# A change to a kernel

A Trainium2 kernel in raw Bass. Each change is traced through the code before it is run; then its result is given, and at the end why.

## The inputs

From the reference program:

~~~python
kernel_name = 'mk_early_fusion_embed_d1_tok_img768_r4_2b1ecd'
~~~

The reference program's inputs, by name, type and shape:

~~~text
x: float32 [64, 3, 224, 224]
x_txt: int32 [64, 32]
L0_tok_ln_gamma: float32 [3840]
L0_tok_ln_beta: float32 [3840]
L0_tok_W: float32 [3840, 192]
L0_tok_b: float32 [192]
L0_txt_tok_table: float32 [50257, 192]
L0_txt_pos_table: float32 [16, 192]
L0_txt_carry_W: float32 [192, 192]
L0_attn_Wqkv_w: float32 [576, 192]
L0_attn_Wqkv_b: float32 [576]
L0_attn_Wproj_w: float32 [192, 192]
L0_attn_Wproj_b: float32 [192]
L0_ffn_w1: float32 [768, 192]
L0_ffn_g1: float32 [192]
L0_ffn_w2: float32 [192, 768]
L0_ffn_g2: float32 [768]
~~~

## The kernel

This version passes the check below. Parts that the changes do not touch are left out, as marked.

~~~python
from contextlib import ExitStack
import concourse.bass as bass
from concourse import mybir
F32 = mybir.dt.float32
BF16 = mybir.dt.bfloat16
F16 = mybir.dt.float16
I32 = mybir.dt.int32
ALU = mybir.AluOpType
ACT = mybir.ActivationFunctionType
AX_X = mybir.AxisListType.X
IMAGES, CH, SIDE, PATCH = 64, 3, 224, 16
GRID = SIDE // PATCH
IMG_TOK, TXT_TOK, DIM = GRID * GRID, 32, 192
TOK = IMG_TOK + TXT_TOK
SHIFTS = 5
PATCH_DIM = PATCH * PATCH * SHIFTS * CH
HEADS, HD = 12, 16
# ... lines 18 to 20 left out
TA = ROWS_A * GRID
TBI = IMG_TOK - TA
TB = TOK - TA
HALF = DIM // 2
GROUPS, PER = 3, 4
OFFS = PATCH // 2 + 1
LO, HI = CH * (PATCH + 2), 64 + CH * (PATCH + 2)
SK = TOK + TB
NCH = HIDDEN // 128
# ... lines 30 to 36 left out
MULT = 2 * OFFS
C_F32 = 128 + 128 + MULT + 128 + 1
PAIR = 2
STEPS = HEADS // PAIR
Q_SPAN = 32768.0
C_SEL = GROUPS * TB
C_MASK = C_SEL + TOK
DENS = GROUPS * TOK
SPREAD = 18
def build(nc, x, x_txt, gamma, beta, tok_w, tok_b, table, pos, carry, qkv_w, qkv_b,
          proj_w, proj_b, w1, g1, w2, g2, cf, cb, out):
    ctx = ExitStack()
    with ctx:
        def sb(name, shape, dt=F32):
            return ctx.enter_context(nc.sbuf_tensor(name, shape, dt))
        def sem(name):
            return ctx.enter_context(nc.semaphore(name))
# ... lines 54 to 56 left out
        w_eff = sb("w_eff", [128, OFFS, DIM + 1])
        xsq = sb("xsq", [128, OFFS, IMG_TOK])
# ... lines 59 to 63 left out
        mult, mult_root = consts[:, 256:256 + OFFS], consts[:, 256 + OFFS:256 + MULT]
        rev = consts[0:BASE, 256 + MULT:384 + MULT]
        low_rows = consts[:, 384 + MULT:C_F32]
# ... lines 67 to 73 stand in the diff
        ones = sb("ones", [128, 128])
        front_st = sb("front_st", [128, 16])
        ln_st = sb("ln_st", [128, 32])
        tok_t = sb("tok_t", [128, 2, DIM])
# ... lines 78 to 84 stand in the diff
        q_lo = [sb(f"q_lo{i}", [128, GROUPS, TOK], F16) for i in range(2)]
        q_mix = [sb(f"q_mix{i}", [128, GROUPS, TOK], F16) for i in range(2)]
# ... lines 87 to 94 stand in the diff
        den_rows = nc.dram_tensor("den_rows", (PER * SPREAD, DENS // SPREAD), F32, kind="Internal").ap()
        g1_b = sb("g1_b", [128, DIM])
        g2_b = sb("g2_b", [128, HIDDEN])
        w1t = sb("w1t", [128, 2, HIDDEN], F16)
        w2t = sb("w2t", [128, NCH, DIM], F16)
        isw = sb("isw", [128, 10])
        colsum = sb("colsum", [128, 3])
# ... lines 102 to 106 left out
        def part(base, lo, n):
            return base[:, lo:lo + n]
# ... lines 109 to 112 left out
        wnat = part(h_all, 15744, 30 * DIM).rearrange("p (k d) -> p k d", d=DIM)
        w1n = part(h_all, 21504, NCH * DIM)
        w2n = part(h_all, 22656, 2 * HIDDEN)
# ... lines 116 to 130 stand in the diff
        wrnd = part(xpix[1][:, :], 1344, 1536)
        probs_f = probs[:, :, :, :].rearrange("p a b c -> p (a b c)")
        N_G = IMAGES * TXT_TOK // 128
        gath = part(probs_f, 0, N_G * DIM).rearrange("p (g d) -> p g d", d=DIM)
        wpn = part(probs_f, N_G * DIM, 2 * GROUPS * 128).rearrange("p (c g k) -> p c g k", c=2, g=GROUPS)
# ... lines 136 to 144 left out
        ps = ctx.enter_context(nc.psum_tensor("ps", [128, 8, 512], F32))
        ps_tok = [ps[:, 0, 0:DIM + 1], ps[:, 0, 256:256 + DIM + 1]]
        ps_stat = ps[:, 0, 200:202]
        ps_q = ps[:, 2:4, :].rearrange("p b (s k) -> p (b s) k", s=2)[:, 0:GROUPS, 0:TOK]
        ps_o = ps_q
        def bank16(b, n, dt):
            return ps[:, b, 0:n // 2].bitcast(dt)
# ... lines 152 to 187 left out
        s_q = sem("queries_high_ready")
        s_mix = sem("queries_mixed")
        s_lo = sem("queries_low_ready")
        s_den = sem("denominators_spread")
        s_rc = sem("denominators_inverted")
        s_row = sem("inverses_stored")
        s_sh = sem("inverses_broadcast")
        s_v = sem("values_copied")
        s_s1 = sem("max_scores_ready")
        s_mx = sem("maxima_ready")
        s_mt = sem("maxima_transposed")
        s_aux = sem("mask_and_maxima_copied")
        s_s2 = sem("scores_ready")
        s_p = sem("probabilities_ready")
        s_causal = sem("later_keys_cleared")
        s_o = sem("attended_ready")
        s_oc = sem("attended_copied")
        s_at = sem("attended_normalised")
        s_z = sem("projection_ready")
        s_h2 = sem("attention_added")
# ... lines 208 to 222 left out
        f_out = sem("rows_stored")
        f_vc = sem("vector_chain_ffn")
        s_apart = {eng: sem(f"waits_apart_{name}") for eng, name in ((nc.vector, "vector"), (nc.gpsimd, "pool"))}
# ... lines 226 to 238 stand in the diff
        def apart(eng):
            eng.sem_inc(s_apart[eng], 1)
        def hcols(n, tile):
            return bass.ds(n * (2 * DIM) + tile * DIM, DIM)
        @block.sync
        def _(sp):
# ... lines 245 to 273 left out
            with nc.allow_non_contiguous_dma("position rows, once"):
# ... lines 275 to 281 left out
            for c in range(2):
                rows = slice(c * HALF, (c + 1) * HALF)
                sp.dma_start(smallw[0:HALF, c, :], carry[rows, :]).then_inc(s_setw, 16)
                sp.dma_start(smallw[0:HALF, 2 + c, :], qkv_w[rows, :]).then_inc(s_setw, 16)
                sp.dma_start(smallw[0:HALF, 4 + c, :], proj_w[rows, :]).then_inc(s_setw, 16)
                sp.dma_start(w2n[0:HALF, c * HIDDEN:(c + 1) * HIDDEN], w2[rows, :]).then_inc(s_ffw, 16)
            sp.dma_start(rowb[0:1, 0:DIM], tok_b.rearrange("(a d) -> a d", a=1)).then_inc(s_setw, 16)
            sp.dma_start(posn[0:BASE, :], pos).then_inc(s_setw, 16)
            sp.dma_start(g1_b[:, :], g1.partition_broadcast(128)).then_inc(s_setw, 16)
            sp.dma_start(g2_b[:, :], g2.partition_broadcast(128)).then_inc(s_setw, 16)
            sp.wait_ge(s_zero, 5)
            sp.dma_start(bias_q[HALF:HALF + 1, :], qkv_b[0:DIM].rearrange("(a d) -> a d", a=1)).then_inc(s_setw, 16)
            for g in range(GROUPS):
                lo = PER * HD * g
                sp.dma_start(wq_pad[HALF:HALF + 1, 0, g, :].rearrange("p (j d) -> p j d", j=PER)[:, :, 0:HD],
                             qkv_b[lo:lo + PER * HD].rearrange("(a j d) -> a j d", a=1, j=PER)).then_inc(s_setw, 16)
# ... lines 298 to 301 left out
            def load_pixels(n, par):
                buf = xpix[par][:, :].rearrange("p (h w) -> p h w", h=GRID)
                rows = x[bass.ds(n, 1)].rearrange("a c (h i) w -> (a c) i h w", i=PATCH)
                for first, col in ((0, 0), (64, 1)):
                    for c in range(CH):
                        sp.dma_start(buf[first + PATCH * c:first + PATCH * (c + 1), :, 0:SIDE - col],
                                     rows[c][:, :, col:]).then_inc(s_x[par], 16)
                    sp.dma_start(buf[first + 48:first + 51, 1:GRID, 0:SIDE - col],
                                 rows[:, PATCH - 1, 0:GRID - 1, col:]).then_inc(s_x[par], 16)
                    sp.dma_start(buf[first + 51:first + 54, 0:GRID - 1, 0:SIDE - col],
                                 rows[:, 0, 1:GRID, col:]).then_inc(s_x[par], 16)
# ... lines 313 to 318 left out
            sp.wait_ge(s_pad, 4)
            load_pixels(1, 1)
            def next_pixels(m, par):
# ... lines 322 to 348 stand in the diff
            step_images(1, 0)
            with sp.Fori(1, PAIRS - 3) as t:
                for par in range(2):
# ... lines 352 to 358 stand in the diff
                    sp.dma_start(out[bass.ds(n, 1), lo:hi, :].rearrange("a t d -> (a t) d"),
                                 y[0:hi - lo, tile, :]).then_inc(f_out, 16)
            sp.wait_ge(f_out, 32 * IMAGES)
# ... lines 362 to 364 left out
        def _(pool):
# ... lines 366 to 374 left out
            def sides(m, par, count):
                pool.wait_ge(s_x[par], 16 * XDMA * count)
                edge = [t.rearrange("p (h w) -> p h w", h=GRID) for t in (side[par][:, :], xpix[par][:, :])]
                src = edge[1][:, :, PATCH - 1:SIDE - 1:PATCH]
                after(pool, s_lrstd, m - 1)
                apart(pool)
                nc.gpsimd.tensor_copy(edge[0][0:LO, :, 1:GRID], src[0:LO]).then_inc(s_side, 1)
                pool.wait_ge(s_side, 2 * m + 1)
                apart(pool)
                nc.gpsimd.tensor_copy(edge[0][64:HI, :, 0:GRID - 1], src[64:HI]).then_inc(s_side, 1)
                pool.wait_ge(s_side, 2 * m + 2)
            def add_squares(m):
                pool.wait_ge(s_sq, m + 1)
                after(pool, s_stat, m)
                for k, (out_, a, b) in enumerate(((xsq[0:HI, 0:4, :], xsq[0:HI, 0:4, :], xsq[0:HI, 4:8, :]),
# ... lines 390 to 392 left out
                    nc.gpsimd.tensor_tensor(out_, a, b, ALU.add).then_inc(s_ssq, 1)
# ... lines 394 to 403 left out
            def clear_later(n, g):
                for e in range(2):
                    pool.wait_ge(s_p, STEPS * n + 2 * g + e + 1)
# ... lines 407 to 417 left out
            def step_images(n, par, count, old=True, newer=True, newest=True):
                if newer:
                    patch_roots(n + 2)
                if old:
                    clear_later(n, 0)
                if newest:
                    sides(n + 3, par, count)
                if old:
                    clear_later(n, 1)
                if newer:
                    norm_roots(n + 2)
                if old:
                    clear_later(n, 2)
                if newest:
                    add_squares(n + 3)
# ... lines 433 to 474 left out
        def _(dve):
# ... lines 476 to 548 left out
            for src, P, n, k, dst in ((w1n, 128, NCH * DIM, 2, wq16_1), (w2n, HALF, 2 * HIDDEN, 3, wq16_2)):
                step(V.tensor_scalar(wrnd[0:P, 0:n], src[0:P], isw[0:P, k:k + 1], 1.0, ALU.mult, ALU.min))
                step(V.tensor_scalar(wrnd[0:P, 0:n], wrnd[0:P, 0:n], -1.0, MAGIC32, ALU.max, ALU.add))
# ... lines 552 to 555 left out
            step(V.tensor_copy(carryT[0:HALF], ps[0:HALF, 2, 0:2 * DIM].rearrange("p (c k) -> p c k", c=2)))
            dve.wait_ge(s_tset, 3)
            tq = ps[0:HALF, 3, 0:2 * DIM].rearrange("p (c k) -> p c k", c=2)
            step(V.tensor_copy(fold[:, :], consts[:, 128:128 + PER * HD]))
            for c in range(2):
                step(V.tensor_scalar(wq_pad[0:HALF, c].rearrange("p g (j e d) -> p (g j) e d", j=PER, e=2),
                                     tq[:, c, :].rearrange("p (h d) -> p h d", d=HD).unsqueeze(2)
                                     .to_broadcast([HALF, HEADS, 2, HD]), isw[0:HALF, 6:7], None, ALU.mult))
            dve.wait_ge(s_tset, 4)
            step(V.tensor_copy(wp_pad[:, 0:2, :], ps[:, 4, 0:2 * DIM].rearrange("p (g k) -> p g k", g=2)))
            step(V.tensor_copy(wp_pad[:, 2, :], ps[:, 5, 0:DIM]))
# ... lines 567 to 574 left out
            step(V.tensor_copy(cs[:, :], ps[:, 2, 0:DIM]))
            dve.wait_ge(s_beta, 1)
            step(V.tensor_tensor(rowb[0:1, 0:DIM], ps[0:1, 5, 256:256 + DIM], rowb[0:1, 0:DIM], ALU.add))
            dve.wait_ge(s_tset, 8)
            step(V.tensor_copy(posr, ps[:, 4, 0:DIM]))
            dve.wait_ge(s_gath, 16 * N_G)
            step(V.tensor_tensor(gath, gath, posr.unsqueeze(1).to_broadcast([128, N_G, DIM]), ALU.add))
            dve.wait_ge(s_tset, 9)
            step(V.tensor_copy(bw[:, :], ps[:, 5, 0:DIM]))
            bias = wq_pad[HALF:HALF + 1, 0].rearrange("p g (j e d) -> p (g j) e d", j=PER, e=2)
            for e in (1, 0):
                step(V.tensor_scalar(bias[:, :, e, :], bias[:, :, 0, :], isw[HALF:HALF + 1, 6:7], None, ALU.mult))
            assert steps[0] == V_SETUP, steps[0]
            links = [0, None]
            def link(ins):
# ... lines 590 to 596 stand in the diff
                    V.tensor_scalar(front_st[0:P, tile:tile + 1], ps_tok[tile][0:P, DIM:DIM + 1],
                                    -1.0 / PATCH_DIM, None, ALU.mult)
                    last = V.tensor_scalar(front_st[0:P, 2 + tile:3 + tile], ps_stat[0:P, tile:tile + 1],
                                           1.0 / PATCH_DIM, EPS_LN, ALU.mult, ALU.add)
                last.then_inc(s_statrd, 1)
                dve.wait_ge(s_statrd, m + 1)
                link(V.tensor_tensor(front_st[:, 4:6], front_st[:, 0:2], front_st[:, 0:2], ALU.mult))
                link(V.tensor_tensor(front_st[:, 4:6], front_st[:, 2:4], front_st[:, 4:6], ALU.subtract))
                V.tensor_scalar(front_st[:, 6:8], front_st[:, 4:6], EPS_LN, None, ALU.max).then_inc(s_fvar, 1)
                for tile, P in enumerate((TA, TBI)):
                    last = V.scalar_tensor_tensor(tok_t[0:P, tile, :], cs[0:P, :], front_st[0:P, tile:tile + 1],
                                                  ps_tok[tile][0:P, 0:DIM], ALU.mult, ALU.add)
                last.then_inc(s_tokrd, 1)
                sums_read()
                dve.wait_ge(s_tokrd, m + 1)
                dve.wait_ge(s_frstd, m + 1)
                for tile, P in enumerate((TA, TBI)):
# ... lines 614 to 620 stand in the diff
                link(last)
                apart(dve)
                for tile, P in enumerate((TA, TB)):
                    last = V.bn_aggr(ln_st[0:P, 12 + 2 * tile:14 + 2 * tile], ln_st[0:P, 6 * tile:6 * tile + 6])
                link(last)
                V.tensor_scalar(ln_st[:, 16:18], ln_st[:, 13:16:2], EPS_LN, None, ALU.add).then_inc(s_lvar, 1)
                before_norm()
                dve.wait_ge(s_lrstd, m + 1)
                after(dve, s_xt, m)
                for tile, P in enumerate((TA, TB)):
                    last = V.tensor_scalar(xn[0:P, tile, :], h_all[0:P, hcols(m, tile)],
                                           ln_st[0:P, 12 + 2 * tile:13 + 2 * tile],
                                           ln_st[0:P, 18 + tile:19 + tile], ALU.subtract, ALU.mult)
                last.then_inc(s_xn, 1)
                assert links[0] == V_FRONT, links[0]
            def split_queries(m, b):
                dve.wait_ge(s_q, m + 1)
                V.scalar_tensor_tensor(q_mix[b][:, :, :], q_hi[b][:, :, :], low_rows, ps_q, ALU.mult,
# ... lines 639 to 665 stand in the diff
                    rows = h_all[0:P, hcols(n, tile)]
                    last = V.tensor_tensor(rows, ps[0:P, 1, tile * 256:tile * 256 + DIM], rows, ALU.add)
                last.then_inc(s_h2, 1)
# ... lines 669 to 700 stand in the diff
            step_images(IMAGES - 4, 1)
            step_images(IMAGES - 3, 0)
# ... lines 703 to 708 stand in the diff
                flinks[0] += 1
                ins.then_inc(f_vc, 1)
                dve.wait_ge(f_vc, flinks[1] + flinks[0])
            def ffn_step(i, b, new=True, mid=True, last_=True, skipped=0):
                m, j, st = i + 1, i - 1, ff_st[:, b, :]
                flinks[:] = [0, (i + 1) * F_LINKS - skipped]
                if new or mid:
                    after(dve, f_g, 2 * i)
                    after(dve, f_q2, i - 2)
                if new:
# ... lines 719 to 726 left out
                    ins = V.tensor_scalar(st[:, 16:18], st[:, 13:16:2], 1.0 + EPS_RMS, EPS_LN * EPS_RMS,
                                          ALU.mult, ALU.add)
                if mid:
                    dve.wait_ge(f_ssq, 2 * j + 2)
                    ins = V.tensor_scalar(st[:, 18:20], gel_sum[:, 1 - b, :], 1.0 / HIDDEN, EPS_RMS, ALU.mult,
                                          ALU.add)
                if new or mid:
                    ins.then_inc(f_var, 1)
                if new:
                    for tile, P in enumerate((TA, TB)):
                        ins = V.scalar_tensor_tensor(v1[0:P, tile, :], h_all[0:P, hcols(m, tile)],
                                                     st[0:P, 12 + 2 * tile:13 + 2 * tile], g1_b[0:P, :],
                                                     ALU.subtract, ALU.mult)
# ... lines 740 to 743 left out
                if last_:
                    o = i - 3
                    dve.wait_ge(f_m2, o + 1)
                    after(dve, f_out, 32 * o)
                    for tile, P in enumerate((TA, TB)):
                        end = V.scalar_tensor_tensor(y[0:P, tile, :], ps[0:P, 1, tile * 256:tile * 256 + DIM],
                                                     st[0:P, 42 + tile:43 + tile], h_all[0:P, hcols(o, tile)],
                                                     ALU.mult, ALU.add)
                    end.then_inc(f_y, 1)
# ... lines 753 to 757 left out
                if new or mid:
# ... lines 759 to 764 left out
                    V.scalar_tensor_tensor(st[:, 36:40], st[:, 32:36], 127.0, st[:, 20:24],
                                           ALU.mult, ALU.mult).then_inc(f_sc, 1)
                if new:
# ... lines 768 to 770 left out
                    for tile, P in enumerate((TA, TB)):
                        ins = V.tensor_scalar(q1[0:P, tile, :], v1[0:P, tile, :], st[0:P, 36 + tile:37 + tile],
                                              MAGIC16, ALU.mult, ALU.add)
                    ins.then_inc(f_q1, 1)
            dve.wait_ge(s_h2, IMAGES)
# ... lines 776 to 780 left out
            with dve.Fori(2, PAIRS - 1) as t:
# ... lines 782 to 789 left out
        def _(act):
            A = nc.scalar.activation
            def edge_squares(m, par, count):
                act.wait_ge(s_x[par], 16 * XDMA * count)
                after(act, s_ssq, 4 * m)
                act.wait_ge(s_side, 2 * (m + 1))
                pixels = xpix[par][0:HI, :].rearrange("p (t m e) -> p e m t", m=8, e=2)[:, 0]
                for o in (0, 7):
                    A(xsq[0:HI, o, :], pixels[:, o, :], ACT.Square, scale=mult_root[0:HI, o:o + 1])
                A(xsq[0:HI, 8, :], side[par][0:HI, :], ACT.Square, scale=mult_root[0:HI, 8:9])
            def inner_squares(m, par):
                pixels = xpix[par][0:HI, :].rearrange("p (t m e) -> p e m t", m=8, e=2)[:, 0]
                A(xsq[0:HI, 1:7, :], pixels[:, 1:7, :], ACT.Square, scale=mult_root[0:HI, 1:2]).then_inc(s_sq, 1)
            def exps(n, g):
                act.wait_ge(s_s2, GROUPS * n + g + 1)
                after(act, s_o, GROUPS * n)
                for e in range(2):
                    A(probs[0:TB, g, 2 * e:2 * e + 2, :], ps[0:TB, 4 + 2 * e:6 + 2 * e, 0:SK], ACT.Exp,
                      scale=isw[0:TB, 7:8]).then_inc(s_p, 1)
            def copy_turned(m):
                act.wait_ge(s_xt, m + 1)
# ... lines 811 to 820 stand in the diff
            def copy_values(m):
                act.wait_ge(s_vp, m + 1)
                after(act, s_o, GROUPS * m)
                A(vaug[0:TB, :, :, 0:HD],
                  ps[0:TB, 1, :].rearrange("p (t d) -> p t d", t=2)[:, :, 0:DIM]
                  .rearrange("p t (h d) -> p t h d", d=HD), ACT.Copy, scale=isw[0:TB, 8:9]).then_inc(s_v, 1)
            def copy_maxima(m):
                act.wait_ge(s_mt, m + 1)
                after(act, s_s2, GROUPS * m)
                A(aux[:, :], bank16(1, SK, BF16), ACT.Copy).then_inc(s_aux, 1)
            def step_images(n, b, par, count, old=True, new=True, newer=True, newest=True):
                if old:
                    exps(n, 0)
                if new:
                    high_queries(n + 1, b)
                if old:
# ... lines 837 to 851 stand in the diff
            act.wait_ge(s_gam, 16 * N_GAM)
            for s in (1, 2):
                act.wait_ge(s_wsrc[s], 16 * W_LOADS[s])
                for j in range(PATCH):
                    last = A(wraw[s][0:CH * PATCH, j, :], wraw[s][0:CH * PATCH, j, :], ACT.Copy,
# ... lines 857 to 860 left out
            spare = ps[:, 1:4, :].rearrange("p b k -> p (b k)")
            A(spare[:, 0:NCH * DIM], w1n, ACT.Abs, accum_out=colsum[:, 0:1]).then_inc(s_abs, 1)
            act.wait_ge(s_abs, 1)
            A(spare[0:HALF, 0:2 * HIDDEN], w2n[0:HALF], ACT.Abs, accum_out=colsum[0:HALF, 1:2]).then_inc(s_abs, 1)
            act.wait_ge(s_vset, V_SETUP)
            edge_squares(0, 0, 1)
            inner_squares(0, 0)
            step_images(-2, 1, 1, 1, old=False, new=False)
            step_images(-1, 0, 0, 2, old=False)
            step_images(0, 1, 1, 2)
            step_images(1, 0, 0, 3)
            with act.Fori(1, PAIRS - 2) as t:
                for par in range(2):
                    step_images(2 * t + par, 1 - par, 1 - par, t + 2 + par)
            step_images(IMAGES - 4, 1, 1, PAIRS)
            step_images(IMAGES - 3, 0, 0, None, newest=False)
            step_images(IMAGES - 2, 1, 1, None, newer=False, newest=False)
            step_images(IMAGES - 1, 0, 0, None, new=False, newer=False, newest=False)
            def quantise(i, b, tile):
                P = (TA, TB)[tile]
                if tile == 0:
                    act.wait_ge(f_sc, i + 2)
                    after(act, f_t2, i - 1)
                ins = A(q2[0:P, tile, :], v2[0:P, 1 - b, tile, :], ACT.Copy, bias=MAGIC16,
# ... lines 885 to 887 left out
            def ffn_step(i, b, new=True, mid=True):
                m, j = i + 1, i - 1
                if new:
                    act.wait_ge(f_t1, m + 1)
                    after(act, f_m1, 2 * m)
                    for tile, P in enumerate((TA, TB)):
                        src = bank16(0, 4 * TB, F16).rearrange("p (t c k) -> p t c k", t=2, c=2)
# ... lines 895 to 906 left out
                if mid:
                    act.wait_ge(f_t2, j + 1)
                    after(act, f_m2, j)
                    for tile, P in enumerate((TA, TB)):
                        src = bank16(6 + tile, NCH * TB, F16).rearrange("p (c k) -> p c k", c=NCH)
# ... lines 912 to 919 left out
            act.wait_ge(s_h2, IMAGES)
# ... lines 921 to 932 left out
        def _(pe):
            MM, TR = nc.tensor.matmul, nc.tensor.transpose
            def patches(m, par, count, first, end):
                if first == 0:
                    pe.wait_ge(s_x[par], 16 * XDMA * count)
                    pe.wait_ge(s_side, 2 * (m + 1))
                    after(pe, s_tokrd, m)
                for i in range(first, end):
                    tile, o = i // OFFS, i % OFFS
                    lo, P = ((0, TA), (TA, TBI))[tile]
                    if o < 8:
                        src = xpix[par][0:HI, :].rearrange("p (t k) -> p t k", k=PATCH)[:, lo:lo + P, 2 * o]
                    else:
                        src = side[par][0:HI, lo:lo + P]
                    last = MM(ps_tok[tile][0:P, :], src, w_eff[0:HI, o, :], start=(o == 0), stop=(o == OFFS - 1))
                if end == 2 * OFFS:
                    last.then_inc(s_front, 1)
# ... lines 950 to 955 left out
            MM(ps[:, 7, 0:3], ones[:, :], colsum[:, :], start=True, stop=True).then_inc(s_tset, 1)
# ... lines 957 to 962 left out
            for g in range(GROUPS):
                for r in range(2):
                    lo = (g % 2) * DIM + r * HALF
                    last = TR(ps[:, 4 + g // 2, lo:lo + HALF], wpn[0:HALF, r, g, :], ident[0:HALF, 0:HALF])
            last.then_inc(s_tset, 1)
            pe.wait_ge(s_weff, 1)
            patches(0, 0, 1, 0, 2 * OFFS)
# ... lines 970 to 977 left out
            for k in range(NCH):
                dst = bank16(6 + k // 3, 3 * DIM, F16)
                for r in range(2):
                    lo = (k % 3) * DIM + r * HALF
                    last = TR(dst[:, lo:lo + HALF], wq16_2[0:HALF, r, 128 * k:128 * k + 128],
# ... lines 983 to 985 left out
            for m in range(OFFS):
                last = MM(ps[:, 2, 0:DIM], ones[0:HI, :], w_eff[0:HI, m, 0:DIM], start=(m == 0), stop=(m == OFFS - 1))
            last.then_inc(s_tset, 1)
            pe.wait_ge(s_vset, READY2 + 6)
            for c in range(2):
                MM(ps[:, 4, 0:DIM], posTr[0:HALF, c, :], carryT[0:HALF, c, :], start=(c == 0), stop=False)
            MM(ps[:, 4, 0:DIM], rev, posn[0:BASE, :], start=False, stop=True).then_inc(s_tset, 1)
            pe.wait_ge(s_vset, READY2 + 12)
            MM(ps[:, 5, 0:DIM], ones[0:1, :], rowb[0:1, 0:DIM], start=True, stop=True).then_inc(s_tset, 1)
            pe.wait_ge(s_vset, V_SETUP)
            def square_turn(m):
                pe.wait_ge(s_ssq, 4 * (m + 1))
                for tile, (lo, P) in enumerate(((0, TA), (TA, TBI))):
                    last = MM(ps_stat[0:P, tile:tile + 1], ssq_sb[0:HI, lo:lo + P], ones[0:HI, 0:1],
                              start=True, stop=True)
# ... lines 1001 to 1007 stand in the diff
                        last = TR(ps[0:HALF, 1, lo:lo + P], xn[0:P, tile, c * HALF:(c + 1) * HALF], ident[0:P, 0:P])
                last.then_inc(s_xt, 1)
            def queries(n):
                pe.wait_ge(s_xts, n + 1)
                after(pe, s_oc, OCS * (n - 1))
                for g in range(GROUPS):
                    for c in range(2):
                        K = HALF + 1 - c
                        last = MM(ps_q[:, g, :], wq_pad[0:K, c, g, :],
                                  xnT[0:K, c, :], start=(c == 0), stop=(c == 1))
                last.then_inc(s_qp, 1)
            def token_values(n, b, newer):
                pe.wait_ge(s_mix, n + 1)
# ... lines 1021 to 1027 stand in the diff
                        last = MM(ps[0:TB, 1, at:at + PER * HD], q_mix[b][:, g, lo:lo + TB], fold[:, :],
# ... lines 1029 to 1046 stand in the diff
                pe.wait_ge(s_mx, MXR * (n + 1))
                pe.wait_ge(s_v, n + 1)
                dst = bank16(1, SK, BF16)
                for lo, P, t in ((0, TB, 1), (TB, TA, 0), (TOK, TB, 1)):
                    last = TR(dst[:, lo:lo + P], nmax[0:P, t, :], ident_b[0:P, 0:P])
                last.then_inc(s_mt, 1)
            def scores(n, b, g):
# ... lines 1054 to 1056 left out
                else:
                    pe.wait_ge(s_p, STEPS * n + 2 * g)
                for j in range(PER):
                    rows = slice(32 * j, 32 * j + 32)
                    MM(ps[0:TB, 4 + j, 0:SK], sel[rows, g, :], aux[rows, :], start=True, stop=False,
                       skip_group_check=True)
                for lo, hi, at in ((0, TOK, TB), (TA, TOK, 0)):
                    for part_ in (q_hi[b], q_lo[b]):
                        for j in range(PER):
                            rows = slice(32 * j, 32 * j + 32)
                            last = MM(ps[0:TB, 4 + j, at:at + hi - lo], part_[rows, g, lo:lo + TB],
                                      q_mix[b][rows, g, lo:hi], start=False, stop=(part_ is q_lo[b] and lo > 0),
                                      skip_group_check=True)
                last.then_inc(s_s2, 1)
            def values(n, g, new):
                pe.wait_ge(s_causal, STEPS * n + 2 * g + 2)
                if g == 0 and new:
                    pe.wait_ge(s_lo, n + 2)
                for tile, (lo, K, at, end) in enumerate(((0, TA, TB, SK), (TA, TB, 0, TB))):
                    for j in range(PER):
                        last = MM(ps_o[32 * j:32 * j + 32, g, lo:TOK], vaug[0:K, tile, PER * g + j, :],
                                  probs[0:K, g, j, at:end], start=(tile == 0), stop=(tile == 1),
                                  skip_group_check=True)
                last.then_inc(s_o, 1)
            def project(n):
                pe.wait_ge(s_at, n + 1)
                for tile, (lo, P) in enumerate(((0, TA), (TA, TB))):
                    for g in range(GROUPS):
# ... lines 1085 to 1131 stand in the diff
            step_images(IMAGES - 4, 1, 1, PAIRS)
            step_images(IMAGES - 3, 0, 0, None, newest=False)
# ... lines 1134 to 1139 stand in the diff
                dst = bank16(0, 4 * TB, F16).rearrange("p (t c k) -> p t c k", t=2, c=2)
                for tile, P in enumerate((TA, TB)):
                    for c in range(2):
# ... lines 1143 to 1145 left out
            def ffn_first(n):
                pe.wait_ge(f_t1s, n + 1)
                for tile, P in enumerate((TA, TB)):
                    if tile == 0:
                        after(pe, f_g, 2 * n)
                    for half in range(2):
                        for c in range(2):
                            last = MM(ps[0:P, 2 + 2 * tile + half, 0:HIDDEN // 2], q1T[0:HALF, tile, c, 0:P],
                                      w1t[0:HALF, c, half * (HIDDEN // 2):(half + 1) * (HIDDEN // 2)],
                                      start=(c == 0), stop=(c == 1))
                    last.then_inc(f_m1, 1)
            def turn_second(n):
                pe.wait_ge(f_q2, n + 1)
                after(pe, f_t2s, n)
# ... lines 1160 to 1164 left out
            def ffn_second(n):
                pe.wait_ge(f_t2s, n + 1)
                after(pe, f_y, n)
                for tile, P in enumerate((TA, TB)):
                    for c in range(NCH):
                        last = MM(ps[0:P, 1, tile * 256:tile * 256 + DIM], q2T[:, tile, c, 0:P], w2t[:, c, :],
# ... lines 1171 to 1181 left out
            pe.wait_ge(s_h2, IMAGES)
# ... lines 1183 to 1194 left out
def shape_constants():
# ... lines 1196 to 1201 left out
    count = np.zeros((LO, 18), np.float32)
# ... lines 1203 to 1209 left out
    mult = np.zeros((128, OFFS), np.float32)
# ... lines 1211 to 1239 left out
        args.append(nc.dram_tensor(name, a.shape, F32, kind="ExternalInput").ap())
# ... lines 1241 to 1244 left out
~~~

## The check

Each version is built for the chip and then run in the instruction-level simulator with its race detector on. The run must end, and the outputs must be finite and agree with the reference within bounds. A version can fail by a data race, a semaphore race, a deadlock, NaN or inf, wrong values, a read of memory that it has not written, or a refusal by the build. The simulator fills memory that was never written with NaN and refuses most reads of bytes that still belong to an earlier tile. The race detector takes semaphore waits and drains, with what follows from them, as order. Queue order serves between TensorE's matmuls and transposes, except in the row-tile case below; on another engine it does not order a compute instruction's write after an earlier compute instruction's read, whatever the distance. It also counts as data races, when nothing orders them, two engines on one PSUM bank and 32-partition quadrant, reads included; two matmuls from different row tiles of one tiling mode into one bank and quadrant; and two Pool instructions in which different Q7 cores both read or both write the same 16 partitions, the cores being counted from each operand's start partition. A wait on an engine's compute instruction covers its earlier compute instructions. Most reads of SBUF or PSUM bytes last written under another tensor's name are refused, padding included.

## Change 1, to the kernel above

~~~diff
--- before.py
+++ after.py
@@ -67,7 +67,7 @@
         maskc = sb("maskc", [128, C_MASK], BF16)
         sel = maskc[:, 0:C_SEL].rearrange("p (g k) -> p g k", g=GROUPS)
         ahead = maskc[:, C_SEL:C_MASK]
-        masked = sb("masked", [128, HEADS, TOK], BF16)
+        masked = sb("masked", [128, 2, 4 * TOK], BF16)
         nmax = sb("nmax", [128, 2, 128], BF16)
         ident_b = sb("ident_b", [128, 128], BF16)
         ident_h = sb("ident_h", [128, 128], F16)
@@ -78,7 +78,6 @@
         xn = sb("xn", [128, 2, DIM])
         xnT = sb("xnT", [128, 2, TOK])
         wq_pad = sb("wq_pad", [128, 2, GROUPS, 128])
-        bias_q = sb("bias_q", [128, DIM])
         fold = sb("fold", [128, PER * HD], F16)
         wp_pad = sb("wp_pad", [128, GROUPS, DIM])
         q_hi = [sb(f"q_hi{i}", [128, GROUPS, TOK], F16) for i in range(2)]
@@ -87,8 +86,8 @@
         vaug = sb("vaug", [128, 2, HEADS, 32])
         aux = sb("aux", [128, SK], BF16)
         probs = sb("probs", [128, GROUPS, PER, SK])
-        o_sb = sb("o_sb", [128, GROUPS, TOK])
-        rden = sb("rden", [128, GROUPS, TOK])
+        o_sb = [sb(f"o_sb{i}", [128, GROUPS, TOK]) for i in range(2)]
+        rden = [sb(f"rden{i}", [128, GROUPS, TOK]) for i in range(2)]
         aT = sb("aT", [128, GROUPS, TOK])
         den = sb("den", [PER * SPREAD, DENS // SPREAD])
         den_inv = sb("den_inv", [PER * SPREAD, DENS // SPREAD])
@@ -116,15 +115,16 @@
         xsq_f = xsq[:, :, :].rearrange("p o t -> p (o t)")
         smallw = part(xsq_f, 0, 6 * DIM).rearrange("p (k d) -> p k d", d=DIM)
         carryT = part(xsq_f, 1152, 2 * DIM).rearrange("p (c k) -> p c k", c=2)
-        o_f = o_sb[:, :, :].rearrange("p g k -> p (g k)")
+        o_f = o_sb[0][:, :, :].rearrange("p g k -> p (g k)")
         gam_s = part(o_f, 0, 80).rearrange("p (s j) -> p s j", s=SHIFTS)
         beta_n = part(o_f, 80, 30)
         posn = part(o_f, 110, DIM)
         posT = part(o_f, 302, 4).rearrange("p (c k) -> p c k", c=2)
         posTr = part(o_f, 306, 256).rearrange("p (c k) -> p c k", c=2)
-        rden_f = rden[:, :, :].rearrange("p g k -> p (g k)")
+        rden_f = rden[0][:, :, :].rearrange("p g k -> p (g k)")
         rowb = part(rden_f, 0, 2 * DIM)
         posr = part(rden_f, 384, DIM)
+        bias_q = aT[:, 0, 0:DIM]
         cb_f = part(xpix[1][:, :], 0, C_MASK)
         wq16_1 = part(xpix[1][:, :], 0, 576).bitcast(F16).rearrange("p (k d) -> p k d", d=DIM)
         wq16_2 = part(xpix[1][:, :], 576, 768).bitcast(F16).rearrange("p (k d) -> p k d", d=HIDDEN)
@@ -226,13 +226,13 @@
         block = ctx.enter_context(nc.Block())
         PAIRS = IMAGES // 2
         XDMA = 10
-        MXR = 3
+        MXR = 6
         OCS = 2
         V_FRONT = 5
         COLSUM = 11
         V_SETUP, T_SETUP = 69, 9
         W_LOADS = [3, 3, 3, 6, 6]
-        S1_ROUNDS = [(0, 0, 3), (1, 0, 2), (1, 2, 3)]
+        S1_ROUNDS = [(t, g0, g1, j0) for t, g0, g1 in ((0, 0, 3), (1, 0, 2), (1, 2, 3)) for j0 in (0, 2)]
         def after(eng, s, value):
             if not (isinstance(value, int) and value <= 0):
                 eng.wait_ge(s, value)
@@ -322,27 +322,26 @@
                 sp.wait_ge(s_front, m + 1)
                 sp.wait_ge(s_sq, m + 1)
                 load_pixels(m + 2, par)
-            def turn_denominators(n):
+            def turn_denominators(n, b):
                 sp.wait_ge(s_oc, OCS * (n + 1))
                 for j in range(PER):
                     row = 32 * j + HD
                     sp.dma_start(den[SPREAD * j:SPREAD * (j + 1), :],
-                                 o_sb[row:row + 1, :, :].rearrange("p g k -> p (g k)")
+                                 o_sb[b][row:row + 1, :, :].rearrange("p g k -> p (g k)")
                                  .rearrange("p (s k) -> p s k", s=SPREAD)).then_inc(s_den, 16)
                 sp.wait_ge(s_rc, n + 1)
                 sp.dma_start(den_rows, den_inv[:, :]).then_inc(s_row, 16)
                 sp.wait_ge(s_row, 16 * (n + 1))
-                after(sp, s_at, n)
                 for j in range(PER):
                     src = den_rows[SPREAD * j:SPREAD * (j + 1), :].rearrange("s k -> (s k)")
-                    sp.dma_start(rden[32 * j:32 * j + 32, :, :].rearrange("p g k -> p (g k)"),
+                    sp.dma_start(rden[b][32 * j:32 * j + 32, :, :].rearrange("p g k -> p (g k)"),
                                  src.partition_broadcast(32)).then_inc(s_sh, 16)
             next_pixels(0, 0)
             next_pixels(1, 1)
             next_pixels(2, 0)
             def step_images(n, par, old=True, load=True):
                 if old:
-                    turn_denominators(n)
+                    turn_denominators(n, 1 - par)
                 if load:
                     next_pixels(n + 3, par)
             step_images(0, 1)
@@ -352,7 +351,7 @@
                     step_images(2 * t + par, 1 - par)
             step_images(IMAGES - 6, 1)
             for n in range(IMAGES - 5, IMAGES):
-                step_images(n, None, load=False)
+                step_images(n, 1 - n % 2, load=False)
             with sp.Fori(0, IMAGES) as n:
                 sp.wait_ge(f_y, n + 1)
                 for tile, (lo, hi) in enumerate(((0, TA), (TA, TOK))):
@@ -590,7 +589,7 @@
                 links[0] += 1
                 ins.then_inc(s_vc, 1)
                 dve.wait_ge(s_vc, links[1] + links[0])
-            def front(m, sums_read, rows_done, before_norm):
+            def front(m, sums_read, before_norm):
                 dve.wait_ge(s_front, m + 1)
                 dve.wait_ge(s_stat, m + 1)
                 for tile, P in enumerate((TA, TBI)):
@@ -614,7 +613,6 @@
                     last = V.scalar_tensor_tensor(h_all[0:P, hcols(m, tile)], tok_t[0:P, tile, :],
                                                 front_st[0:P, 8 + tile:9 + tile], bw[0:P, :], ALU.mult, ALU.add)
                 link(last)
-                rows_done()
                 apart(dve)
                 for tile, P in enumerate((TA, TB)):
                     last = V.bn_stats(ln_st[0:P, 6 * tile:6 * tile + 6], h_all[0:P, hcols(m, tile)])
@@ -639,27 +637,28 @@
                                        ALU.add).then_inc(s_mix, 1)
                 V.tensor_tensor(q_lo[b][:, :, :], ps_q, q_hi[b][:, :, :], ALU.subtract).then_inc(s_lo, 1)
             def maxima(n, r):
-                t, g0, g1 = S1_ROUNDS[r]
+                t, g0, g1, j0 = S1_ROUNDS[r]
                 k = (TA, TOK)[t]
                 if r == 0:
                     after(dve, s_mt, n)
                 dve.wait_ge(s_s1, MXR * n + r + 1)
                 later = ahead[0:TB, (TA, 0)[t]:(TA, 0)[t] + k]
                 apart(dve)
-                for j in range(PER):
+                for j in range(j0, j0 + 2):
                     for g in range(g0, g1):
                         col = 32 * j + g
-                        last = V.tensor_tensor_reduce(masked[0:TB, PER * (g - g0) + j, 0:k],
+                        at = ((g - g0) * 2 + j - j0) * k
+                        last = V.tensor_tensor_reduce(masked[0:TB, j0 // 2, at:at + k],
                                                       ps[0:TB, 4 + j, (g - g0) * k:(g - g0 + 1) * k], later,
                                                       1.0, LOWEST, ALU.add, ALU.max, nmax[0:TB, t, col:col + 1])
                 last.then_inc(s_mx, 1)
             def invert(n):
                 dve.wait_ge(s_den, 16 * PER * (n + 1))
                 V.reciprocal(den_inv[:, :], den[:, :]).then_inc(s_rc, 1)
-            def normalise(n):
+            def normalise(n, b):
                 dve.wait_ge(s_sh, 16 * PER * (n + 1))
                 after(dve, s_z, n)
-                V.tensor_tensor(aT[:, :, :], o_sb[:, :, :], rden[:, :, :], ALU.mult).then_inc(s_at, 1)
+                V.tensor_tensor(aT[:, :, :], o_sb[b][:, :, :], rden[b][:, :, :], ALU.mult).then_inc(s_at, 1)
             def add_attention(n):
                 dve.wait_ge(s_z, n + 1)
                 for tile, P in enumerate((TA, TB)):
@@ -669,32 +668,28 @@
             def step_images(n, b, prev=True, old=True, new=True, newer=True):
                 def weigh():
                     if prev:
-                        normalise(n - 1)
+                        normalise(n - 2, 1 - b)
                 def split():
                     if new:
                         split_queries(n + 1, b)
-                def add():
-                    if prev:
-                        add_attention(n - 1)
                 if newer:
                     links[:] = [0, (n + 2) * V_FRONT]
-                    front(n + 2, weigh, split, add)
+                    front(n + 2, weigh, split)
                 else:
                     weigh()
                     split()
-                    add()
-                if new:
-                    maxima(n + 1, 0)
-                    maxima(n + 1, 1)
+                if prev:
+                    add_attention(n - 2)
+                if new:
+                    for r in range(MXR):
+                        maxima(n + 1, r)
                 if old:
                     invert(n)
-                if new:
-                    maxima(n + 1, 2)
             dve.wait_ge(s_text, 64)
             step_images(-2, 1, prev=False, old=False, new=False)
             step_images(-1, 0, prev=False, old=False)
             step_images(0, 1, prev=False)
-            step_images(1, 0)
+            step_images(1, 0, prev=False)
             with dve.Fori(1, PAIRS - 2) as t:
                 for par in range(2):
                     step_images(2 * t + par, 1 - par)
@@ -703,6 +698,7 @@
             step_images(IMAGES - 2, 1, newer=False)
             step_images(IMAGES - 1, 0, new=False, newer=False)
             step_images(IMAGES, 1, old=False, new=False, newer=False)
+            step_images(IMAGES + 1, 0, old=False, new=False, newer=False)
             F_LINKS = 6 + 1
             flinks = [0, None]
             def flink(ins):
@@ -811,10 +807,10 @@
                 after(act, s_qp, m)
                 A(xnT[0:HALF, :, :], ps[0:HALF, 1, 0:2 * TOK].rearrange("p (c k) -> p c k", c=2),
                   ACT.Copy).then_inc(s_xts, 1)
-            def copy_attended(n, lo, hi):
+            def copy_attended(n, b, lo, hi):
                 act.wait_ge(s_o, GROUPS * n + hi)
-                after(act, s_at, n)
-                A(o_sb[:, lo:hi, :], ps_o[:, lo:hi, :], ACT.Copy).then_inc(s_oc, 1)
+                after(act, s_at, n - 1)
+                A(o_sb[b][:, lo:hi, :], ps_o[:, lo:hi, :], ACT.Copy).then_inc(s_oc, 1)
             def high_queries(m, b):
                 act.wait_ge(s_qp, m + 1)
                 A(q_hi[b][:, :, :], ps_q, ACT.Copy).then_inc(s_q, 1)
@@ -837,15 +833,14 @@
                     exps(n, 1)
                     exps(n, 2)
                 if old:
-                    copy_attended(n, 0, 2)
+                    copy_attended(n, 1 - b, 0, 2)
                 if newest:
                     edge_squares(n + 3, par, count)
+                    inner_squares(n + 3, par)
                 if old:
-                    copy_attended(n, 2, 3)
+                    copy_attended(n, 1 - b, 2, 3)
                 if newer:
                     copy_turned(n + 2)
-                if newest:
-                    inner_squares(n + 3, par)
                 if new:
                     copy_values(n + 1)
                     copy_maxima(n + 1)
@@ -1001,7 +996,7 @@
                 last.then_inc(s_stat, 1)
             def turn(n):
                 pe.wait_ge(s_xn, n + 1)
-                after(pe, s_h2, n - 2)
+                after(pe, s_h2, n - 3)
                 for c in range(2):
                     for tile, P in enumerate((TA, TB)):
                         lo = c * TOK + tile * TA
@@ -1021,7 +1016,7 @@
                 if newer:
                     pe.wait_ge(s_xts, n + 2)
                 else:
-                    pe.wait_ge(s_h2, n - 1)
+                    pe.wait_ge(s_h2, n - 2)
                 for tile, lo in enumerate((0, TA)):
                     for g in range(GROUPS):
                         at = tile * 256 + g * PER * HD
@@ -1029,18 +1024,19 @@
                                   start=True, stop=True)
                 last.then_inc(s_vp, 1)
             def score_round(n, b, r):
-                t, g0, g1 = S1_ROUNDS[r]
+                t, g0, g1, j0 = S1_ROUNDS[r]
                 if r == 0:
                     pe.wait_ge(s_mix, n + 1)
+                    after(pe, s_p, STEPS * n - 1)
+                elif r == 1:
                     after(pe, s_p, STEPS * n)
                 else:
-                    pe.wait_ge(s_mx, MXR * n + r)
+                    pe.wait_ge(s_mx, MXR * n + r - 1)
                 lo, hi, k = (0, TB, TA) if t == 0 else (TA, TOK, TOK)
-                out_ = [ps[0:TB, 4 + j, 0:(g1 - g0) * k].rearrange("p (g k) -> p g k", k=k) for j in range(PER)]
                 for g in range(g0, g1):
-                    for j in range(PER):
+                    for j in range(j0, j0 + 2):
                         rows = slice(32 * j, 32 * j + 32)
-                        last = MM(out_[j][:, g - g0, :], q_mix[b][rows, g, lo:hi], q_hi[b][rows, g, 0:k],
+                        last = MM(ps[0:TB, 4 + j, (g - g0) * k:(g - g0 + 1) * k], q_mix[b][rows, g, lo:hi], q_hi[b][rows, g, 0:k],
                                   start=True, stop=True, skip_group_check=True)
                 last.then_inc(s_s1, 1)
             def turn_maxima(n):
@@ -1085,47 +1081,53 @@
                         last = MM(ps[0:P, 1, tile * 256:tile * 256 + DIM], aT[:, g, lo:lo + P], wp_pad[:, g, :],
                                   start=(g == 0), stop=(g == GROUPS - 1))
                 last.then_inc(s_z, 1)
-            P1, P2, P3, P4 = 2, 4, 9, 14
+            CUTS = [2, 5, 7, 10, 13]
             def step_images(n, b, par, count, prev=True, old=True, new=True, newer=True, newest=True):
-                def part_of_patches(first, end):
+                def part_of_patches(k):
                     if newest:
-                        patches(n + 3, par, count, first, end)
+                        patches(n + 3, par, count, ([0] + CUTS)[k], (CUTS + [2 * OFFS])[k])
+                def rounds(first, end):
+                    if new:
+                        for r in range(first, end):
+                            score_round(n + 1, b, r)
                 if old:
                     scores(n, 1 - b, 0)
-                if newer:
-                    square_turn(n + 2)
                 if new:
                     queries(n + 1)
                 if old:
                     scores(n, 1 - b, 1)
                 if prev:
-                    project(n - 1)
+                    project(n - 2)
                 if old:
                     scores(n, 1 - b, 2)
                     values(n, 0, new)
                     values(n, 1, new)
-                part_of_patches(0, P1)
-                if new:
-                    score_round(n + 1, b, 0)
+                part_of_patches(0)
+                rounds(0, 2)
                 if old:
                     values(n, 2, new)
                 if newer:
                     turn(n + 2)
-                part_of_patches(P1, P2)
-                if new:
-                    score_round(n + 1, b, 1)
+                rounds(2, 3)
+                part_of_patches(1)
+                rounds(3, 4)
+                if new:
                     token_values(n + 1, b, newer)
-                part_of_patches(P2, P3)
-                if new:
-                    score_round(n + 1, b, 2)
-                part_of_patches(P3, P4)
+                part_of_patches(2)
+                rounds(4, 5)
+                part_of_patches(3)
+                rounds(5, 6)
+                part_of_patches(4)
                 if new:
                     turn_maxima(n + 1)
-                part_of_patches(P4, 2 * OFFS)
+                part_of_patches(5)
+                if newest:
+                    square_turn(n + 3)
+            square_turn(0)
             step_images(-2, 1, 1, 1, prev=False, old=False, new=False)
             step_images(-1, 0, 0, 2, prev=False, old=False)
             step_images(0, 1, 1, 2, prev=False)
-            step_images(1, 0, 0, 3)
+            step_images(1, 0, 0, 3, prev=False)
             with pe.Fori(1, PAIRS - 2) as t:
                 for par in range(2):
                     step_images(2 * t + par, 1 - par, 1 - par, t + 2 + par)
@@ -1134,6 +1136,7 @@
             step_images(IMAGES - 2, 1, 1, None, newer=False, newest=False)
             step_images(IMAGES - 1, 0, 0, None, new=False, newer=False, newest=False)
             step_images(IMAGES, 1, 1, None, old=False, new=False, newer=False, newest=False)
+            step_images(IMAGES + 1, 0, 0, None, old=False, new=False, newer=False, newest=False)
             def turn_first(n):
                 pe.wait_ge(f_q1, n + 1)
                 after(pe, f_t1s, n)
~~~

### Trace

1. The hunks, in order.
 - `masked` becomes `[128, 2, 4 * TOK]`.
 - `bias_q` loses its tensor and becomes `aT[:, 0, 0:DIM]`.
 - `o_sb` and `rden` become pairs; the setup views use element 0.
 - `MXR` goes 3 to 6; `S1_ROUNDS` gains `j0`.
 - SP: `turn_denominators(n, b)` uses `o_sb[b]` and `rden[b]` and loses `after(sp, s_at, n)`. `den`, `den_inv`, `den_rows` stay single.
 - DVE: `front` loses `rows_done`; `maxima` handles two values of `j` a round; `normalise` and `add_attention` move to image n-2; one more tail step.
 - ACT: `copy_attended` takes `b` and waits `s_at` n-1; `inner_squares` moves earlier.
 - PE: `s_h2` waits drop by one; score rounds use bank pairs; `project(n - 2)`; patches are recut; `square_turn(n + 3)` ends the step, with `square_turn(0)` in front.

2. `masked` bounds. TOK is 196 + 32 = 228, so each half holds 912. The rounds with t=1, g 0 to 2 end at 4 × 228 = 912, which fits. t=0 needs 6 × TA, and since TA is a row tile of at most 128 this is at most 768. Reuse of one half: round r+2 writes the half of round r. `score_round` r+2 waits `s_mx >= MXR * n + r + 1`, so maxima 0 to r are done, and the DVE then waits `s_s1`. Ordered. Across images, `s_mix` is incremented on the DVE after the earlier image's maxima, and round 0 on the PE waits for it.

3. Banks of the rounds. j0=0 uses banks 4 and 5, j0=2 banks 6 and 7. For image n, round 0 waits `s_p >= 6n - 1`, which is the e=0 exp of group 2 of image n-1, the last reader of banks 4 and 5. Round 1 waits 6n, covering banks 6 and 7. Round 2 waits `6n + 1` of `s_mx`, so maxima 0 has left banks 4 and 5; round 5 waits 6n + 4, which covers round 3. Head j always lands in bank 4 + j, so two row tiles never share a bank. Closed.

4. `bias_q` inside `aT`. Row 96 columns 0 to 191 lie inside 228. The DMA write comes in setup, after `s_zero` 5, under the name of `aT`. The first other write to `aT` is `normalise(0)` in DVE step 2. Its consumers are in lines left out; setup ends before that by `V_SETUP`. Nothing printed contradicts it.

5. Bank 0 and `square_turn`. Its `start=True` clears the written bits of the whole bank on its quadrants, as the Trainium skill's PSUM page states. Could it cut an open patch sum? It now follows `part_of_patches(5)`, which ends at `2 * OFFS`, so both patch groups are closed. The DVE's reads of image m-1 precede it through `after(pe, s_tokrd, m)` in `patches`. Before step -2 only `square_turn(0)` runs, after `patches(0)`. Image 1 follows in step -2. The counts of `s_stat` hold.

6. Does the PE wait there form a cycle? `square_turn(n+3)` needs `add_squares(n+3)`. On Pool that follows `norm_roots(n+2)`, which needs the DVE's `front(n+2)`, fed by `s_front` and `s_stat` of n+2 from PE step n-1. ACT's `inner_squares(n+3)` now precedes `copy_turned`. `normalise(n-2)` inside `front` needs the SP broadcast of n-2, whose `invert(n-2)` ended DVE step n-2. No cycle appears.

7. Bank 1. PE step n has `project(n-2)`, then `turn(n+2)` waiting `s_h2 >= n - 1`. `add_attention(n-2)` raises it to exactly n-1. `token_values(n+1)` without `newer` waits (n+1) - 2 = n-1. The last projections are in steps 64 and 65, for images 62 and 63, which both engines have.

8. Parities. Image 0: ACT `1 - 1` = 0, SP `1 - 1` = 0, DVE step 2 has b=1, so 0. Image 1: all give 1. Tail: SP passes `1 - n % 2`, giving `n % 2`; DVE step 65 has b=0, so 1 for image 63. They agree.

9. `o_sb[b]` and `rden[b]` reuse. `copy_attended(n)` waits `s_at >= n - 1`, so `normalise(n-2)` has read both, and that waited for `s_sh` of n-2, hence for the denominators' DMA. SP then waits `s_oc` of n, so the broadcast of n into `rden[b]` follows too. The removed `after(sp, s_at, n)` is not missed for `rden`.

10. The single buffers. `den`: its reader `invert(n)` raises `s_rc`, which SP awaits before image n+1. `den_inv`: the store of n is awaited by `s_row` before SP loads `den` for n+1, so `invert(n+1)` is ordered after it. `den_rows` remains: what orders the write `sp.dma_start(den_rows, den_inv[:, :])` of image 1 after the four broadcasts of image 0 that read `den_rows`? Those raise `s_sh` to 64. The only printed wait on `s_sh` is in `normalise`.

11. Following that through. Before the write of image 1, SP has waited `s_oc >= 4`, `s_rc >= 2`, and, in `next_pixels(3)`, `s_front` and `s_sq` at 4.
 - `s_oc` 4: `copy_attended(1)` has `after(act, s_at, 0)`, which is no wait. Before the change it was `s_at >= 1`, thus `normalise(0)`, thus `s_sh >= 64`.
 - `s_rc` 2: `invert(1)` ends DVE step 1. `normalise(0)` now sits in DVE step 2, behind it.
 - `s_front` and `s_sq` 4: patches and squares of image 3, from step 0.
 PE `project(0)`, the consumer of `s_at` 1, is also in step 2. No path reaches `s_sh` 64. For a middle image, n=10, the write has `s_at >= 9`, thus `normalise(8)` and `s_sh >= 576`; broadcast 9 needs 640, which is awaited only in DVE step 11. The same gap recurs to image 63.

12. Does the shared SP queue close it? The Trainium skill's DMA page says that nothing orders DMAs across the 16 engines and that the completion semaphore is the ordering available. The check takes waits and drains as order, and its queue-order exception is TensorE only. So the write of `den_rows` is unordered after an earlier read: a DRAM race.

13. A companion fault: image 1's broadcasts may add to `s_sh` while image 0's are in flight, before `normalise(0)` has passed its wait of 64, so different increments can meet that wait. These come after image 1's `den_rows` write and its `s_row` wait, so the data race is met earlier.

14. Ranking. The `den_rows` write-after-read is missing on every schedule and is met at image 1; the `s_sh` ambiguity follows from the same delayed `normalise`. Rounds, banks, parities and waits elsewhere close. The forecast is a data race on `den_rows`, with the semaphore race the next likeliest report.

Verdict before the run: it fails with a data race (chance of passing: 13 in 100).

### Result

The version failed with a data race.

~~~text
RaceCondition: Single-core race (core 0)
WRITE(den_rows) without proper synchronization with prior op READ(den_rows) that updates inverses_broadcast to 16, but this WRITE only waited on inverses_broadcast >= 0. Both are SDMA packets (numbered per (queue, engine) ring, over the whole run, in the order their producers registered them): prior is packets on HWDGE queue of SP (qSPDynamicHW) engines 0,1,2,3,4,5,6,7,8,9,10,11,12,13,14,15 (#130 on engine 0); current is packets on HWDGE queue of SP (qSPDynamicHW) engines 0,1,2,3,4,5,6,7,8,9,10,11 (#148 on engine 0): the two DMAs spray these bytes over their engines differently (or the simulat [cut]
Prior Instruction I-198 :  SP DMACopy wait:S[inverses_stored]>=16 out=[dt.float32@rden0_set:[[684, 32], [1, 684]]] in=[dt.float32@den_rows_set:[[0, 32], [1, 684]]] queue=qSPDynamicHW mode=Copy oob_is_err=True cce_op=AluOpType.bypass single_packet=False ant_dge_precooked=True  update:S[inverses_broadcast]+=16
Current Instruction I-220 :  SP DMACopy wait:S[denominators_inverted]>=2 out=[dt.float32@den_rows_set:[[38, 72], [1, 38]]] in=[dt.float32@den_inv_set:[[38, 72], [1, 38]]] queue=qSPDynamicHW mode=Copy oob_is_err=True cce_op=AluOpType.bypass single_packet=False ant_dge_precooked=True  update:S[inverses_stored]+=16
~~~

## Trying a fix

Steps 10 and 11 found this: I-198 is a broadcast reading `den_rows` for image 0, and I-220 is image 1's store, with `s_rc` at 2 but `s_sh` only at 0. One wait on `s_sh` before the store also cures step 13.

~~~diff
--- before.py
+++ after.py
@@ -331,4 +331,5 @@
                                  .rearrange("p (s k) -> p s k", s=SPREAD)).then_inc(s_den, 16)
                 sp.wait_ge(s_rc, n + 1)
+                after(sp, s_sh, 16 * PER * n)
                 sp.dma_start(den_rows, den_inv[:, :]).then_inc(s_row, 16)
                 sp.wait_ge(s_row, 16 * (n + 1))
~~~

For image n the store now follows all `16 * PER * n` earlier increments, so no broadcast still reads `den_rows`. The next image's increments follow those that `normalise` counts. SP has already issued the broadcasts and they await nothing further, so no cycle arises; image 0 gets no wait. The remaining risk is a second fault, most likely in the setup users of `aT` or in the recut PE order, whose lines are partly left out. Chance of passing: 84 in 100.

The patched version passed the check.

The pass confirms that the wait on `s_sh`, with what it implies, is enough in the simulator; the patched version was not run on a chip. It cures the fault, since the one `den_rows` tensor needs this order. SP gives up overlapping a store with the previous image's broadcasts; the doubled `o_sb` and `rden` and the later `normalise` stay. The same wait could close `turn_denominators`, but there it would also hold back `next_pixels`. Step 13's half was not tested alone.

## Why change 1 failed

The deciding rule is on the Trainium skill's DMA page: nothing orders DMAs across the 16 engines, and only the full completion semaphore says that one has ended. Before the change, `after(act, s_at, n)` in `copy_attended` supplied that order through `normalise(n-1)`. By that page a chip has the same hazard: an unfinished broadcast could read the next image's inverses. How often is not run.

The trace in hindsight. Steps 10 and 11 decided it and hold.

Step 12 reaches the right conclusion, but its ground that queue order serves only for TensorE is too wide for DMAs. Within one ring, that is one queue of one DMA engine, a later packet's write does come after an earlier packet's read. That does not help here, because the message puts the broadcast on engines 0 to 15 and the store on engines 0 to 11, and nothing is ordered across engines.

Step 4 rests on left-out consumers of `bias_q`, and step 6 on left-out Pool lines. The patched version keeps both unchanged and passes, which settles them for the simulator. Step 13's second fault was not reported in the failing run. The patched version does not have it: the next image's increments of `s_sh` are ordered after those that `normalise` counts, though not after its wait.

To carry over. When a pipeline stage is delayed by one image and its buffers are doubled, check every buffer on that path, the DRAM scratch and the completion semaphore included, for a wait that the old, tighter handshake supplied indirectly.
